# A change to a kernel

A Trainium2 kernel in raw Bass. Each change is traced through the code before it is run; then its result is given, and at the end why.

## The inputs

The reference program's inputs, by name, type and shape:

~~~text
L0_attn_hidden_states: float32 [8, 512, 256]
L0_attn_Wq: float32 [256, 384]
L0_attn_Wk: float32 [256, 384]
L0_attn_Wv: float32 [256, 384]
L0_attn_Wa: float32 [256, 6]
L0_attn_Wb: float32 [256, 6]
L0_attn_Wg: float32 [256, 384]
L0_attn_Wo: float32 [384, 256]
L0_attn_conv_q: float32 [384, 4]
L0_attn_conv_k: float32 [384, 4]
L0_attn_conv_v: float32 [384, 4]
L0_attn_rms_w: float32 [64]
L0_ffn_centroids: float32 [16, 256]
L0_ffn_gate_bias: float32 [16]
L0_ffn_wg_s: float32 [256, 256]
L0_ffn_wu_s: float32 [256, 256]
L0_ffn_wd_s: float32 [256, 256]
L0_ffn_wg: float32 [16, 256, 128]
L0_ffn_wu: float32 [16, 256, 128]
L0_ffn_wd: float32 [16, 128, 256]
L1_attn_W_K: float32 [16, 128, 256]
L1_attn_W_Q: float32 [16, 128, 256]
L1_attn_W_V: float32 [16, 128, 256]
L1_attn_W_O: float32 [256, 2048]
L1_ffn_lut: float32 [16]
L1_ffn_gate_idx: int32 [688, 256]
L1_ffn_up_idx: int32 [688, 256]
L1_ffn_down_idx: int32 [256, 688]
~~~

## The kernel

This version passes the check below. Parts that the changes do not touch are left out, as marked.

~~~python
from contextlib import ExitStack
import math
import numpy as np
import concourse.bass as bass
from concourse import mybir
ALU = mybir.AluOpType
ACT = mybir.ActivationFunctionType
F32 = mybir.dt.float32
F32R = mybir.dt.float32r
BF16 = mybir.dt.bfloat16
I32 = mybir.dt.int32
AX_X = mybir.AxisListType.X
P = 128
NB, T, D = 8, 512, 256
NT = T // P
KD = D // P
HEADS0, PAIRS = 6, 32
ROW = HEADS0 * PAIRS
TAPS = 4
EPS = 1e-5
NEXP, NSHARED = 16, 2
NE = NEXP + NSHARED
SHARED_RATIO = 0.1
NH, DH = 16, 128
NPAIR = NH // 2
QUADS = NH // 4 - 1
# ... lines 27 to 36 stand in the diff
PI_HI = 6.28125
PI_LO = TWO_PI - PI_HI
PI_MAX = 3.1415925
RSQRT_SEED = float(0x5F3759DF)
START = 1
LN_LINKS = 14
NU = NB // 2
UT = 2 * NT
RT = 3
SPLIT_ROW = 1
NTILE = 80
EW = 3 * D
GATHER = 2
EARLY_CHUNKS = 2
EARLY_ENTRIES = (3, 8, 4, 9, 8)
LATE_ENTRIES = 5
INDEX_LOADS = (0, 1, 7, 13, 20, 27)
SCATTERS = (0, 6, 11, 16)
NG = NB * NH
FFN_PARTS = 8
FC = FW // FFN_PARTS
H_STATS3, H_CHAIN3, H_APPLY3, H_TURN3 = 0, 1, 2, 3
H_UNIT = 4
H_GATHER, H_MIX = 0, 5
H_STATS2, H_CHAIN2, H_APPLY2, H_TURN2 = 7, 8, 9, 10
H_DOWN = 11
H_STORE = 13
def two_layer_program(nc, x_in, w0, wab, cw, invf, rmsw, wo0, cent, gbias, wexp, iota16, tri, tileno, wpair, fidx, lut, out):
    ctx = ExitStack()
    with ctx:
        def sb(name, shape, dt=F32):
            return ctx.enter_context(nc.sbuf_tensor(name, shape, dt))
        def sem(name):
            return ctx.enter_context(nc.semaphore(name))
        xsort = nc.dram_tensor("tokens_by_expert", [NTILE * P, D], F32, kind="Internal").ap()
        ysort = nc.dram_tensor("expert_results", [NTILE * P, D], F32, kind="Internal").ap()
        x1 = nc.dram_tensor("x1_between_stages", [NB, T, D], F32, kind="Internal").ap()
        bank = [ctx.enter_context(nc.psum_tensor(f"bank{i}", [P, 512], F32)) for i in range(8)]
        ident = sb("ident", [P, P])
        causal = sb("causal", [P, 2 * P], BF16)
        xs = [sb(f"xs{i}", [P, NT, D]) for i in range(3)]
        xn = sb("xn", [P, NT, D])
        stats = sb("stats", [P, NT, 6])
# ... lines 80 to 83 left out
        luts = sb("luts", [P, LUTN])
# ... lines 85 to 88 left out
        with ExitStack() as first_layer:
            def sa(name, shape, dt=F32):
                return first_layer.enter_context(nc.sbuf_tensor(name, shape, dt))
            with ExitStack() as raw:
                w8raw = raw.enter_context(nc.sbuf_tensor("w8raw", [P, KD, 8, ROW], F32))
            ge_even, go_even = (sa(name, [P, RT, T]) for name in ("ge0", "go0"))
            w8 = [sa(f"w8_{part}", [P, KD, 8, ROW], F32R) for part in ("high", "low")]
            ge_odd, go_odd = (sa(name, [P, RT, T]) for name in ("ge1", "go1"))
            ge, go = [ge_even, ge_odd], [go_even, go_odd]
            ve, vo, sn, cs, al, be = (sa(name, [P, RT, T]) for name in ("ve", "vo", "sn", "cs", "al", "be"))
            sq = [sa(f"sq{i}", [P, 2, T]) for i in range(2)]
            oe, oo = (sa(name, [P, 2, T]) for name in ("oe", "oo"))
            tt = sa("tt", [P, 4, T])
            ang = [sa(f"ang{i}", [P, T]) for i in range(2)]
            turns = [sa(f"turns{i}", [P, T]) for i in range(2)]
            hT2 = [sa(f"hT2_{part}", [P, 2, KD, T], F32R) for part in ("high", "low")]
            xlate = [sa(f"xlate{i}", [P, NT, D]) for i in range(2)]
            xu = [[xs[0], xs[1]], [xs[2], xn], xlate]
            xn1 = [sa(f"xn1{i}", [P, NT, D]) for i in range(2)]
            xm = [sa(f"xm{i}", [P, NT, D]) for i in range(2)]
            hm = sa("hm", [P, 2, KD, T])
            act4 = tt
            sg2 = turns
            wsh = sa("wsh", [P, NSHARED, EW])
            wo_all = sa("wo_all", [P, 2, D])
            wo_rest = sa("wo_rest", [P, 2, D])
            wabs = sa("wabs", [P, KD, 2, HEADS0])
            cws = sa("cws", [P, 2, 4, TAPS])
            invfs = sa("invfs", [P, 1])
            rmsws = sa("rmsws", [P, 2])
            cents = sa("cents", [P, KD, NEXP])
            gbiass = sa("gbiass", [P, UT, NEXP])
            iotas = sa("iotas", [P, UT, NEXP])
            tilenos = sa("tilenos", [P, 1])
            half_pi = sa("half_pi", [P, 1])
            headsum = sa("headsum", [P, 4])
            zero = sa("zero", [P, D])
            before32 = sa("before32", [P, P])
            before = sa("before", [P, P], BF16)
            all_bf = sa("all_bf", [P, P], BF16)
            statsu = [sa(f"statsu{i}", [P, UT, 6]) for i in range(2)]
            mvu = [sa(f"mvu{i}", [P, UT, 2]) for i in range(2)]
            vau, rtu, ryu, nbu = ([sa(f"{name}{i}", [P, UT]) for i in range(2)] for name in ("vau", "rtu", "ryu", "nbu"))
            va48, rt48, ry48 = (sa(name, [P, NT * RT * 4]) for name in ("va48", "rt48", "ry48"))
            rexp = sa("rexp", [P, NT * RT * 4, PAIRS])
            aff, bia, r1, r2, pick, place, lower = (
                sa(name, [P, UT, NEXP]) for name in ("aff", "bia", "r1", "r2", "pick", "place", "lower"))
            picks = sa("picks", [P, UT, NEXP], BF16)
            m1 = sa("m1", [P, UT])
            two = sa("two", [P, UT, 2])
            fill = [sa(f"fill{i}", [P, NEXP]) for i in range(2)]
            ntile = [sa(f"ntile{i}", [P, NEXP]) for i in range(2)]
            need, upto, first, newest, shift, jump, one16 = (
                sa(name, [P, NEXP]) for name in ("need", "upto", "first", "newest", "shift", "jump", "one16"))
# ... lines 143 to 149 stand in the diff
                return experts_pass.enter_context(nc.sbuf_tensor(name, shape, dt))
            xt = [sx(f"xt{i}", [P, 2, D]) for i in range(4)]
            ey = [sx(f"ey{i}", [P, 2, D]) for i in range(4)]
            xT = [sx(f"xT{i}", [P, KD, P]) for i in range(2)]
            esg = [sx(f"esg{i}", [P, P]) for i in range(2)]
            eh = [sx(f"eh{i}", [P, P]) for i in range(2)]
            ehT = [sx(f"ehT{i}", [P, P]) for i in range(2)]
            sx("over_odd_gates", [P, 7 * P])
            wres = sx("wres", [P, NEXP, EW])
            sx("over_scratch", [P, 10 * T])
            equal = [sx(f"equal{i}", [P, LC], BF16) for i in range(2)]
            fidx_bf = [sx(f"fidx_bf{i}", [P, LC], BF16) for i in range(2)]
            fidxs = sx("fidxs", [P, NB, LC], I32)
        def split(name, shape):
            return [sb(f"{name}_{part}", shape, F32R) for part in ("high", "low")]
        fw2 = split("fw2", [P, FW])
        h2 = [split(f"h2{i}", [P, KD, T]) for i in range(2)]
        f2 = split("f2", [P, KD, T])
        yg = sb("yg", [P, NT, 2, D])
        q2 = split("q2", [P, T])
        k2 = split("k2", [P, T])
        v2 = [split(f"v2{i}", [P, NT, 2, DH]) for i in range(2)]
        pr = sb("pr", [P, NT, T])
        p2 = split("p2", [P, 3, T])
        z2 = split("z2", [P, T])
        negmax = sb("negmax", [P, NT])
        rsum = sb("rsum", [P, NT])
        rinv = sb("rinv", [P, NT])
        fsg = [sb(f"fsg{i}", [P, T]) for i in range(2)]
        ft = [sb(f"ft{i}", [P, T]) for i in range(2)]
        wraw = [sb(f"wraw{i}", [P, 6 * D]) for i in range(2)]
        wraw_o = [sb(f"wraw_o{i}", [P, 2, D]) for i in range(2)]
        wqk2 = [split(f"wqk{i}", [P, 2, KD, DH]) for i in range(2)]
        wv2 = [split(f"wv{i}", [P, KD, 2 * DH]) for i in range(2)]
# ... lines 184 to 192 stand in the diff
        s_made2 = sem("consts_selected")
        s_setup = sem("setup_by_vector")
        s_w8h = sem("l0_weights_high")
        s_w8l = sem("l0_weights_split")
        s_x = [sem(f"unit_loaded{i}") for i in range(3)]
        s_x1s = [sem(f"unit_stored{i}") for i in range(3)]
        s_ln1 = sem("unit_ln1_statistics")
        s_xn1 = sem("unit_ln1_normalised")
        s_t1 = sem("unit_ln1_transposed")
        s_hh = sem("unit_input_high")
        s_hl = sem("unit_input_split")
        s_pv = sem("l0_conv_products")
        s_pg = sem("l0_gate_products")
        s_ft = sem("l0_first_taps")
        s_cb = [sem(f"l0_conv{name}_done") for name in ("q", "k", "e", "o")]
        s_n1 = sem("l0_turns_biased")
        s_n = sem("l0_turns")
        s_rng = sem("l0_angle_reduced")
        s_abs = sem("l0_angle_abs")
        s_trig = sem("l0_sin_cos")
        s_gr = sem("l0_gates_read")
        s_ab = sem("l0_alpha_beta")
        s_bm = sem("l0_beta_taken")
        s_scan = sem("l0_scanned")
        s_sq = sem("l0_squares")
        s_gm = sem("l0_gate_taken")
        s_ms = sem("l0_square_sums")
        s_rr = sem("l0_rms")
        s_re = sem("l0_rms_spread")
        s_rT = sem("l0_rms_transposed")
        s_y = sem("l0_gated")
        s_o0 = sem("l0_out_product")
        s_res = sem("l0_residual")
        s_l0 = sem("l0_chain")
        s_ln2 = sem("unit_ln2_statistics")
        s_xm = sem("unit_ln2_normalised")
        s_t2 = sem("unit_ln2_transposed")
        s_hm = sem("unit_router_input")
        s_lg = sem("router_logits")
        s_lgc = sem("router_logits_clamped")
        s_ex = sem("router_exp")
        s_pk = sem("router_picks")
        s_rk = sem("router_ranks")
# ... lines 236 to 305 left out
        s_fg = sem("ffn_gate_product")
        s_fu = sem("ffn_up_product")
        s_fs = sem("ffn_silu")
        s_fm = sem("ffn_activation")
        s_fh = sem("ffn_activation_high")
        s_fa = sem("ffn_activation_split")
# ... lines 312 to 314 left out
        block = ctx.enter_context(nc.Block())
# ... lines 316 to 324 left out
        def row_parts(r):
            if r == SPLIT_ROW:
                return ((slice(0, P), 1, slice(P // 2, ROW)), (slice(0, P // 2), 0, slice(P, ROW)))
            return ((slice(0, P), r // 2, slice(0, P)),)
# ... lines 329 to 340 left out
        def _(sp):
# ... lines 342 to 361 left out
            def load_indices(c):
                if c >= 2:
                    sp.wait_ge(s_lidx, c - 1)
                sp.dma_start(fidxs[:, c, :], fidx[c, :, :]).then_inc(s_fidx[c % 2], 16)
# ... lines 366 to 419 left out
        def _(pool):
# ... lines 421 to 434 left out
            def gate_taken(u, r):
# ... lines 436 to 438 left out
                for gate, scanned in ((ge, oe), (go, oo)):
                    ins = pool.tensor_tensor(gate[u % 2][:, r, :], gate[u % 2][:, r, :], scanned[:, n % 2, :], ALU.mult)
# ... lines 441 to 471 left out
            def low_qk_weights(g, e, r):
                high, low = (w[:].rearrange("p c k n -> p (c k n)") for w in wqk2[e])
                pool.wait_ge(s_wqh, g + 1)
                pool.tensor_tensor(low, wraw[r][:, 2 * e * D:2 * (e + 1) * D], high.bitcast(F32), ALU.subtract
                                   ).then_inc(s_wq, 1)
            def low_v_weights(n, r):
                high, low = (w[:].rearrange("p k n -> p (k n)") for w in wv2[r])
                pool.wait_ge(s_wvh, n + 1)
                pool.tensor_tensor(low, wraw[r][:, 4 * D:6 * D], high.bitcast(F32), ALU.subtract).then_inc(s_wv, 1)
# ... lines 481 to 484 left out
            def low_ffn_weights(n):
                pool.wait_ge(s_fwh, n + 1)
                pool.tensor_tensor(fw2[1][:, n * FC:(n + 1) * FC], fws[:, n * FC:(n + 1) * FC],
# ... lines 488 to 518 left out
        def _(sc):
            sc.wait_ge(s_made2, 4)
            def high(dst, src, done, scale=1.0):
                sc.activation(dst, src, ACT.Copy, scale=scale).then_inc(done, 1)
# ... lines 523 to 530 left out
            def input_high(u):
                for j in range(4):
                    sc.wait_ge(s_t1, 4 * u + j + 1)
                    high(hT2[0][:, j // KD, j % KD, :], bank[j][:], s_hh)
# ... lines 535 to 563 left out
            def gates(u, places):
                for p in places:
# ... lines 566 to 568 left out
                    if quant < 6:
                        dst = (ge, go)[quant - 4][u % 2][:, r, :]
                        sc.activation(dst, src, ACT.Silu).then_inc(s_gr, 1)
# ... lines 572 to 604 left out
            def shared_silu(u, n):
# ... lines 606 to 610 left out
                sc.activation(sg2[n % 2][:], bank[4 + 2 * (n % 2)][:], ACT.Silu).then_inc(s_ss, 1)
            unit_apply(0, 0, xu[0], xn1, s_xn1, s_ln1)
            sc.wait_ge(s_setup, 2)
            high(w8[0][:].rearrange("p k q n -> p (k q n)"), w8raw[:].rearrange("p k q n -> p (k q n)"), s_w8h)
# ... lines 615 to 682 left out
            def tile_silu(t):
# ... lines 684 to 686 left out
                sc.activation(esg[t % 2][:], bank[2 + t % 2][:, 0:P], ACT.Silu).then_inc(s_es, 1)
# ... lines 688 to 702 left out
            def layer_norm_high(n, b, dst, bank0):
                sc.wait_ge(s_hTp[n], b + 1)
                for k in range(KD):
                    high(dst[0][:, k, :], bank[bank0 + k][:], s_hTa[n])
            def high_qk(g):
                sc.wait_ge(s_q, g + 1)
                high(q2[0][:], bank[0][:], s_qh, SCALE)
                sc.wait_ge(s_k, g + 1 + 2 * START)
                high(k2[0][:], bank[1][:], s_kh)
            def high_v(c, src):
                sc.wait_ge(s_v, c + 1 + 3 * START)
                high(v2[c // 2 % 2][0][:, 2 * (c % 2):2 * (c % 2) + 2].rearrange("p t h n -> p (t h n)"), src, s_vh)
            def high_qk_weights(g):
# ... lines 716 to 719 left out
                high(wqk2[e][0][:].rearrange("p c k n -> p (c k n)"), wraw[r][:, 2 * e * D:2 * (e + 1) * D], s_wqh)
            def high_v_weights(n):
# ... lines 722 to 724 left out
                    sc.wait_ge(s_v, 2 * n - 2 + 3 * START)
                high(wv2[r][0][:].rearrange("p k n -> p (k n)"), wraw[r][:, 4 * D:6 * D], s_wvh)
            def high_out_weights(g):
                e, r = g % 2, g // 2 % 2
                sc.wait_ge(s_wro[r], 16 * (g // 4 + 1))
                if g >= 2:
                    sc.wait_ge(s_o, 2 * g - 2 + 3 * START)
                high(wo2[e][0][:], wraw_o[r][:, e, :], s_woh)
            def high_ffn_weights(n):
                if n == 0:
                    sc.wait_ge(s_lut, NB * LUTN)
                high(fw2[0][:, n * FC:(n + 1) * FC], fws[:, n * FC:(n + 1) * FC], s_fwh)
            for t in range(NTILE + 4):
                if t < NTILE:
                    tile_input(t)
                if t >= 5 and t % 2 == 1:
                    store_tiles((t - 5) // 2)
                if 0 <= t - 1 < NTILE:
                    tile_silu(t - 1)
                if 0 <= t - 2 < NTILE:
                    tile_turned(t - 2)
                if 0 <= t - 3 < NTILE:
                    tile_result(t - 3)
                if t == 40:
                    high_qk_weights(0)
                    high_qk_weights(1)
                    high_v_weights(0)
                    high_v_weights(1)
                    high_out_weights(0)
            def softmax(g):
                for n, tiles in enumerate(SCORE_BANKS):
                    sc.wait_ge(s_mx, 3 * g + n + 1)
                    for i in tiles:
                        ins = sc.activation(pr[:, i, 0:(i + 1) * P], score(i), ACT.Exp, bias=negmax[:, i:i + 1],
                                            accum_out=rsum[:, i:i + 1])
                ins.then_inc(s_e, 1)
            def high_probs(g):
                for n in range(3):
                    sc.wait_ge(s_t, 3 * g + n + 1)
                    high(p2[0][:, n, 0:PROB_COLS[n]], bank[2 + n][:, 0:PROB_COLS[n]], s_ph)
            def high_z(g):
                sc.wait_ge(s_z, g + 1)
                high(z2[0][:], bank[0][:], s_zh)
            def silu(b, m):
# ... lines 769 to 780 stand in the diff
            def head(g):
                b, h = divmod(g, NH)
                softmax(g)
                if g + 1 < NG:
                    high_qk(g + 1)
                    high_out_weights(g + 1)
                if b > 0 and H_UNIT < h <= H_UNIT + NM:
                    high_unit(b - 1, h - H_UNIT - 1)
                high_probs(g)
                if g + 2 < NG:
                    high_v(g + 2, bank[5][:])
                    high_qk_weights(g + 2)
                if b > 0 and h == H_TURN3:
                    layer_norm_high(3, b - 1, f2, 6)
                if b > 0 and 0 <= h - H_UNIT < NM:
                    silu(b - 1, h - H_UNIT)
                if b + 1 < NB and h == H_TURN2:
                    layer_norm_high(2, b + 1, h2[(b + 1) % 2], 6)
                if g % 2 and g // 2 + 2 < NG // 2:
                    high_v_weights(g // 2 + 2)
                if g < FFN_PARTS:
                    high_ffn_weights(g)
                high_z(g)
                if b > 0 and h == H_STORE:
                    store_out(b - 1)
            stored(sc)
            layer_norm_high(2, 0, h2[0], 6)
            high_qk(0)
            high_v(0, bank[5][:])
            high_v(1, bank[2][:])
            for g in range(NG):
                head(g)
            last = NB - 1
            layer_norm_high(3, last, f2, 6)
            silu(last, 0)
            for m in range(NM):
                if m + 1 < NM:
                    silu(last, m + 1)
                high_unit(last, m)
            store_out(last)
            for i in range(3):
                sc.wait_ge(s_st2[i], 16 * len(range(i, NB, 3)))
        @block.vector
        def _(v):
# ... lines 825 to 841 left out
            def low(parts, src, done, at=lambda part: part[:], scale=None):
                high_ = at(parts[0]).bitcast(F32)
                if scale is None:
                    v.tensor_tensor(at(parts[1]), src, high_, ALU.subtract).then_inc(done, 1)
                else:
                    v.scalar_tensor_tensor(at(parts[1]), src, scale, high_, ALU.mult, ALU.subtract).then_inc(done, 1)
            def layer_norm_low(n, b, dst, bank0):
                for k in range(KD):
                    v.wait_ge(s_hTa[n], b * KD + k + 1)
                    low(dst, bank[bank0 + k][:], s_hTv[n], lambda part: part[:, k, :])
# ... lines 852 to 870 left out
            def input_low(u):
                for j in range(4):
                    v.wait_ge(s_hh, 4 * u + j + 1)
                    low(hT2, bank[j][:], s_hl, lambda part: part[:, j // KD, j % KD, :])
            def tap(r, quant, s):
                return cws[:, r % 2, quant, TAPS - 1 - s:TAPS - s]
            def conv_rest(dst, src, r, quant, done, count):
                for s in range(1, TAPS):
                    ins = v.scalar_tensor_tensor(dst[:, s:T], src[:, 0:T - s], tap(r, quant, s), dst[:, s:T],
# ... lines 880 to 925 left out
            def gated(u, r):
# ... lines 927 to 929 left out
                for gate in (ge, go):
                    ins = v.tensor_tensor(gate[u % 2][:, r, :], gate[u % 2][:, r, :], src, ALU.mult)
# ... lines 932 to 1012 left out
            def unpack_index(c):
                v.wait_ge(s_fidx[c % 2], 16 * (c // 2 + 1))
                if c >= 2:
                    v.wait_ge(s_leq, LUTN * (c - 1))
                v.tensor_copy(fidx_bf[c % 2][:], fidxs[:, c, :]).then_inc(s_lidx, 1)
            def unpack_equal(c, e):
                n = c * LUTN + e
# ... lines 1020 to 1023 left out
            def unpack_add(c, e):
                n = c * LUTN + e
                dst = fws[:, c * LC:(c + 1) * LC]
# ... lines 1027 to 1033 left out
            unpacked = [0]
            def unpack_to(total):
                for n in range(unpacked[0], total):
                    c, e = divmod(n, LUTN)
# ... lines 1038 to 1041 left out
                unpacked[0] = max(total, unpacked[0])
# ... lines 1043 to 1088 left out
                router_picks(x)
                for n in range(2):
                    shared_product(x, n)
                places(x)
                router_weights(x)
                for n in range(2, 4):
                    shared_product(x, n)
                if y + 1 < NU:
                    input_low(y + 1)
                for ab in range(2):
                    shared_add(x, ab)
            x = NU - 1
            for r in range(RT):
                rotate_scan(x, r)
            unpack_to(sum(EARLY_ENTRIES[:1]))
            rms(x)
            for r in range(RT):
                gated(x, r)
            for ab in range(2):
                unpack_to(sum(EARLY_ENTRIES[:ab + 2]))
                residual(x, ab)
                unit_stats(1, xu[x % 3], ab)
            unit_norm(1, s_ln2)
            unpack_to(sum(EARLY_ENTRIES[:4]))
            router_picks(x)
            shared_product(x, 0)
            places(x)
            router_weights(x)
            for n in range(1, 4):
                shared_product(x, n)
            for ab in range(2):
                shared_add(x, ab)
            v.sem_inc(s_col, 1)
            v.wait_ge(s_rowp, 1)
            v.tensor_copy(expert_row[:], bank[7][0:1, 0:NTILE]).then_inc(s_row, 1)
            def tile_product(t):
                v.wait_ge(s_es, t + 1)
                if t >= 2:
                    v.wait_ge(s_eu, t - 1)
                v.tensor_tensor(eh[t % 2][:], esg[t % 2][:], bank[2 + t % 2][:, P:2 * P], ALU.mult).then_inc(s_ea, 1)
            early = sum(EARLY_ENTRIES)
            unpack_to(early)
            for t in range(NTILE):
# ... lines 1132 to 1137 stand in the diff
                v.wait_ge(s_kh, g + 1)
                low(k2, bank[1][:], s_kl)
            def low_v(c, src):
                v.wait_ge(s_vh, c + 1)
                low(v2[c // 2 % 2], src, s_vl,
                    lambda part: part[:, 2 * (c % 2):2 * (c % 2) + 2].rearrange("p t h n -> p (t h n)"))
            def norm_stats(n, b):
                if n == 2:
                    v.wait_ge(s_mix, 2 * b + 2)
                else:
                    v.wait_ge(s_ob, NH * (b + 1) + START)
                for i in range(NT):
                    ins = v.bn_stats(stats[:, i, :], xs[b % 3][:, i, :])
                ins.then_inc(s_lnc[n], 1)
            def norm_chain(n, b):
                done = [1]
                v.wait_ge(s_lnc[n], b * LN_LINKS + 1)
                def link(ins):
                    done[0] += 1
                    ins.then_inc(s_lnc[n], 1)
                    v.wait_ge(s_lnc[n], b * LN_LINKS + done[0])
                v.tensor_tensor(mv[:, :, 0], stats[:, :, 1], stats[:, :, 4], ALU.add)
                v.tensor_tensor(rt[:, 0:NT], stats[:, :, 1], stats[:, :, 4], ALU.subtract)
                link(v.tensor_tensor(mv[:, :, 1], stats[:, :, 2], stats[:, :, 5], ALU.add))
                v.tensor_scalar(mv[:, :, 0], mv[:, :, 0], 0.5, None, ALU.mult)
                v.tensor_scalar(mv[:, :, 1], mv[:, :, 1], 1.0 / D, EPS, ALU.mult, ALU.add)
                link(v.tensor_tensor(rt[:, 0:NT], rt[:, 0:NT], rt[:, 0:NT], ALU.mult))
                link(v.scalar_tensor_tensor(va[:, 0:NT], rt[:, 0:NT], 0.25, mv[:, :, 1], ALU.mult, ALU.add))
                rsqrt(ry, rt, va, NT, link)
                assert done[0] == LN_LINKS
            def norm_apply(n, b):
                if n == 3:
                    v.wait_ge(s_hTp[2], min(b + 2, NB))
                else:
                    if b >= 2:
                        v.wait_ge(s_hTp[3], b - 1)
                for i in range(NT):
                    ins = v.tensor_scalar(xn[:, i, :], xs[b % 3][:, i, :], mv[:, i, 0:1], ry[:, i:i + 1],
                                          ALU.subtract, ALU.mult)
                ins.then_inc(s_xn[n], 1)
            def score_max(g):
                for n, tiles in enumerate(SCORE_BANKS):
                    v.wait_ge(s_s, 3 * g + n + 1)
                    diagonal = DIAGONALS[n]
                    v.tensor_tensor(diagonal, diagonal, causal[:, 0:diagonal.shape[-1]], ALU.add).then_inc(s_msk, 1)
                    v.wait_ge(s_msk, 3 * g + n + 1)
                    for i in tiles:
                        ins = v.tensor_reduce(negmax[:, i:i + 1], score(i), AX_X, ALU.max, negate=True)
                    ins.then_inc(s_mx, 1)
            def low_probs(g):
                for n in range(3):
                    v.wait_ge(s_ph, 3 * g + n + 1)
                    low(p2, bank[2 + n][:, 0:PROB_COLS[n]], s_pl, lambda part: part[:, n, 0:PROB_COLS[n]])
            def low_z(g):
                v.wait_ge(s_zh, g + 1)
                low(z2, bank[0][:], s_zl)
            def invert_sums(g):
                v.wait_ge(s_ob, g + START)
                v.wait_ge(s_e, g + 1)
                v.reciprocal(rinv[:], rsum[:]).then_inc(s_ri, 1)
            def add_out(g):
                xb = xs[g // NH % 3]
                v.wait_ge(s_ri, g + 1)
                v.wait_ge(s_ob, g + START)
                if g % NH == 0:
                    v.wait_ge(s_xn[2], g // NH + 1)
                for n in range(2):
                    v.wait_ge(s_o, 2 * g + n + 1 + 3 * START)
                    for i in (2 * n, 2 * n + 1):
                        ins = v.scalar_tensor_tensor(xb[:, i, :], bank[6 + n][:, (i % 2) * D:(i % 2 + 1) * D],
                                                     rinv[:, i:i + 1], xb[:, i, :], ALU.mult, ALU.add)
# ... lines 1209 to 1221 stand in the diff
                v.tensor_tensor(x2, bank[6 + n][:], x2, ALU.add).then_inc(s_fadd, 1)
            def head(g):
                b, h = divmod(g, NH)
                score_max(g)
                if g > 0:
                    add_out(g - 1)
                if g + 1 < NG:
                    low_qk(g + 1)
                if b > 0 and H_UNIT < h <= H_UNIT + NM:
                    ffn_low(b - 1, h - H_UNIT - 1)
                low_probs(g)
                invert_sums(g)
                if g + 2 < NG:
                    low_v(g + 2, bank[5][:])
                if b > 0:
                    if h == H_STATS3:
                        norm_stats(3, b - 1)
                    if h == H_CHAIN3:
                        norm_chain(3, b - 1)
                    if h == H_APPLY3:
                        norm_apply(3, b - 1)
                    if h == H_TURN3:
                        layer_norm_low(3, b - 1, f2, 6)
                    if 0 <= h - H_UNIT < NM:
                        ffn_product(b - 1, h - H_UNIT)
                    if 0 <= h - H_DOWN < 2:
                        ffn_add(b - 1, h - H_DOWN)
                if b + 1 < NB:
                    if 0 <= h - H_MIX < 2:
                        mix(b + 1, h - H_MIX)
                    if h == H_STATS2:
                        norm_stats(2, b + 1)
                    if h == H_CHAIN2:
                        norm_chain(2, b + 1)
                    if h == H_APPLY2:
                        norm_apply(2, b + 1)
                    if h == H_TURN2:
                        layer_norm_low(2, b + 1, h2[(b + 1) % 2], 6)
                low_z(g)
            def mix(b, c):
                if c == 0:
                    v.wait_ge(s_x1[b % 3], 16 * (b // 3 + 1))
                    for i in range(NT):
# ... lines 1265 to 1295 left out
            layer_norm_low(3, last, f2, 6)
            ffn_product(last, 0)
            for m in range(NM):
                if m + 1 < NM:
# ... lines 1300 to 1304 left out
        def _(pe):
# ... lines 1306 to 1313 left out
            def parts(pair, at):
                return [at(t) for t in pair]
            def project3(dst, w_at, x):
                for k in range(KD):
                    ins = mm3(dst, [w_at(part, k) for part in range(2)], parts(x, lambda t: t[:, k, :]),
                              k == 0, k == KD - 1)
                return ins
# ... lines 1321 to 1328 left out
            def rows_product(dst, quant, r):
                for at, ab, cols in row_parts(r):
                    for k in range(KD):
                        ins = mm3(dst[at, :], parts(w8, lambda t: t[:, k, quant, cols]),
# ... lines 1333 to 1357 left out
            def rms_turn(u, r):
# ... lines 1359 to 1361 left out
                for i in range(NT):
                    at = (i * RT + r) * 4
                    ins = pe.transpose(bank[(6, 7, 4)[r]][:, i * P:(i + 1) * P],
                                       rexp[:, at:at + 4, :].rearrange("p h c -> p (h c)"), ident[:])
                ins.then_inc(s_rT, 1)
            def out_product(u, ab):
# ... lines 1368 to 1370 left out
                half = slice(ab * P // 2, (ab + 1) * P // 2)
# ... lines 1372 to 1392 left out
            def shared_gate_up(u, n):
# ... lines 1394 to 1399 left out
                for part, done in ((0, s_sg), (1, s_su)):
                    for k in range(KD):
                        at = k * D + part * P
                        ins = mm(bank[b0 + part][:], wsh[:, e, at:at + P], hm[:, ab, k, :], start=(k == 0),
# ... lines 1404 to 1534 left out
            def make_qk(g):
# ... lines 1536 to 1539 left out
                project3(bank[0][:], lambda part, k: wqk2[e][part][:, 0, k, :], h_).then_inc(s_q, 1)
                project3(bank[1][:], lambda part, k: wqk2[e][part][:, 1, k, :], h_).then_inc(s_k, 1)
            def make_v(c, dst):
# ... lines 1543 to 1547 left out
                for i in range(2):
                    for k in range(KD):
                        at = (2 * half + i) * P
                        ins = mm3(dst[:, 2 * i * DH:2 * (i + 1) * DH], parts(h_, lambda t: t[:, k, at:at + P]),
                                  parts(wv2[n % 2], lambda t: t[:, k, :]), k == 0, k == KD - 1)
                ins.then_inc(s_v, 1)
            def turn(n, b):
                pe.wait_ge(s_xn[n], b + 1)
                for k in range(KD):
                    for i in range(NT):
                        ins = pe.transpose(bank[6 + k][:, i * P:(i + 1) * P], xn[:, i, k * P:(k + 1) * P], ident[:])
                ins.then_inc(s_hTp[n], 1)
            def scores(g):
                pe.wait_ge(s_ql, g + 1)
                pe.wait_ge(s_kl, g + 1)
                for tiles in SCORE_BANKS:
                    for i in tiles:
                        ins = mm3(score(i), parts(q2, lambda t: t[:, i * P:(i + 1) * P]),
                            parts(k2, lambda t: t[:, 0:(i + 1) * P]), True, True)
                    ins.then_inc(s_s, 1)
            def transpose_probs(g):
                pe.wait_ge(s_e, g + 1)
                for tiles in PROB_TILES:
                    for j in tiles:
                        n, c = prob_at(j)
                        for i in range(j, NT):
                            at = c + (i - j) * P
                            ins = pe.transpose(bank[2 + n][:, at:at + P], pr[:, i, j * P:(j + 1) * P], ident[:])
                    ins.then_inc(s_t, 1)
            def make_z(g):
                pe.wait_ge(s_vl, 2 * (g // 2) + 2)
                done = 0
                for n, tiles in enumerate(PROB_TILES):
                    pe.wait_ge(s_pl, 3 * g + n + 1)
                    for t_ in tiles:
                        n_, c = prob_at(t_)
                        done += 1
                        ins = mm3(bank[0][:, t_ * P:T], parts(v2[g // 2 % 2], lambda t: t[:, t_, g % 2, :]),
                                  parts(p2, lambda t: t[:, n_, c:c + T - t_ * P]), done == 1, done == NT)
                ins.then_inc(s_z, 1)
            def project_out(g):
                pe.wait_ge(s_wo, g + 1)
                pe.wait_ge(s_zl, g + 1)
                pe.wait_ge(s_ob, g + START)
                for n in range(2):
                    for i in (2 * n, 2 * n + 1):
                        ins = mm3(bank[6 + n][:, (i % 2) * D:(i % 2 + 1) * D],
# ... lines 1595 to 1606 stand in the diff
                pe.wait_ge(s_fa, (b + 1) * NM)
                for i in (2 * n, 2 * n + 1):
                    for m in range(NM):
                        ins = mm3(bank[6 + n][:, (i % 2) * D:(i % 2 + 1) * D],
                                  parts(fa2, lambda t: t[:, m, i * P:(i + 1) * P]), [w[:, m, :] for w in down],
                                  m == 0, m == NM - 1)
                ins.then_inc(s_fd, 1)
            def extra(g):
                b, h = divmod(g, NH)
                if b > 0:
                    if h == H_TURN3:
                        pe.wait_ge(s_ob, g + START)
                        turn(3, b - 1)
                    if 0 <= h - H_UNIT < NM:
                        pe.wait_ge(s_ob, g + START)
                        ffn_unit(b - 1, h - H_UNIT)
                    if 0 <= h - H_DOWN < 2:
                        pe.wait_ge(s_ob, g + START)
                        ffn_down(b - 1, h - H_DOWN)
                if b + 1 < NB and h == H_TURN2:
                    pe.wait_ge(s_ob, g + START)
                    turn(2, b + 1)
            def extra_read(g):
                b, h = divmod(g, NH)
                if b > 0:
                    if h == H_TURN3:
                        pe.wait_ge(s_hTv[3], b * KD)
                    if 0 <= h - H_UNIT < NM:
                        pe.wait_ge(s_fm, (b - 1) * NM + h - H_UNIT + 1)
                    if 0 <= h - H_DOWN < 2:
                        pe.wait_ge(s_fadd, 2 * (b - 1) + h - H_DOWN + 1)
                if b + 1 < NB and h == H_TURN2:
                    pe.wait_ge(s_hTv[2], (b + 2) * KD)
            def head(g):
                if g > 0:
                    extra_read(g - 1)
                    project_out(g - 1)
                if g + 1 < NG:
                    make_qk(g + 1)
                transpose_probs(g)
                if g + 2 < NG:
                    pe.wait_ge(s_vl, g + 2)
                    make_v(g + 2, bank[5])
# ... lines 1650 to 1666 left out
            turn(3, last)
            for m in range(NM):
                if m > 0:
                    pe.wait_ge(s_fm, last * NM + m)
                ffn_unit(last, m)
            pe.wait_ge(s_fm, last * NM + NM)
            for n in range(2):
                ffn_down(last, n)
_OUT = (NB, T, D)
def kernel(**inputs):
    import concourse.bacc as bacc
    from concourse.bass_utils import run_bass_kernel_spmd
    a = {k: np.asarray(v) for k, v in inputs.items()}
    def halves(w, parity):
        return w[..., parity::2]
    def kt(w):
        return w.reshape(KD, P, -1).transpose(1, 0, 2)
    wq, wk, wv, wg = (a["L0_attn_W" + c] for c in "qkvg")
    w0 = np.stack([halves(wq, 0), halves(wk, 0), halves(wv, 0), halves(wv, 1), halves(wg, 0), halves(wg, 1)], 1)
    w0 = kt(w0.reshape(D, -1)).reshape(P, KD, 6, ROW)
    wab = kt(np.concatenate([a["L0_attn_Wa"], a["L0_attn_Wb"]], 1)).reshape(P, KD, 2, HEADS0)
    cq, ck, cv = (a["L0_attn_conv_" + c].T for c in "qkv")
    cw = np.stack([halves(cq, 0), halves(ck, 0), halves(cv, 0), halves(cv, 1)])
    cw = np.stack([cw[..., :P], np.tile(cw[..., P:], 2)])
    cw = cw.transpose(3, 0, 1, 2)
    invf = np.tile((1.0 / 10000.0 ** (np.arange(0, 64, 2, dtype=np.float32) / np.float32(64))).astype(np.float32), 4)
    rw = np.tile(a["L0_attn_rms_w"].reshape(PAIRS, 2), (4, 1))
    wo0 = a["L0_attn_Wo"].reshape(ROW, 2, D)
    cent = kt(a["L0_ffn_centroids"].T)
    gb = np.tile(a["L0_ffn_gate_bias"], (P, UT, 1))
    gate = np.concatenate([a["L0_ffn_wg"], a["L0_ffn_wg_s"].reshape(D, NSHARED, P).transpose(1, 0, 2)])
    up = np.concatenate([a["L0_ffn_wu"], a["L0_ffn_wu_s"].reshape(D, NSHARED, P).transpose(1, 0, 2)])
    down = np.concatenate([a["L0_ffn_wd"], a["L0_ffn_wd_s"].reshape(NSHARED, P, D)])
    def ekt(w):
        return w.reshape(NE, KD, P, P).transpose(0, 2, 1, 3).reshape(NE, P, D)
    gate_up = np.stack([ekt(gate).reshape(NE, P, KD, P), ekt(up).reshape(NE, P, KD, P)], 3).reshape(NE, P, 2 * D)
    wexp = np.concatenate([gate_up, down], 2)
    tri = np.triu(np.ones((P, P), np.float32), 1)
    tileno = np.arange(P, dtype=np.float32)[:, None]
    iota = np.tile(np.arange(NEXP, dtype=np.float32), (P, UT, 1))
    wq1, wk1, wv1 = (a["L1_attn_W_" + c] for c in "QKV")
    qk = np.stack([wq1, wk1], 1).reshape(NPAIR, 2, 2, DH, KD, P).transpose(0, 5, 1, 2, 4, 3).reshape(NPAIR, P, -1)
    vw = wv1.reshape(NPAIR, 2, DH, KD, P).transpose(0, 4, 3, 1, 2).reshape(NPAIR, P, -1)
# ... lines 1710 to 1719 stand in the diff
    named = dict(x=x, w0=w0, wab=wab, cw=cw, invf=invf[:, None], rmsw=rw, wo0=wo0, cent=cent,
                 gbias=gb, wexp=wexp, iota=iota, tri=tri, tileno=tileno, wpair=wpair, fidx=fidx, lut=lut)
    nc = bacc.Bacc("TRN2", target_bir_lowering=False, num_devices=1)
    arrays, args = {}, []
    for name, arr in named.items():
        arr = np.ascontiguousarray(arr)
        arrays[f"in_{name}"] = arr
        args.append(nc.dram_tensor(f"in_{name}", arr.shape, mybir.dt.from_np(arr.dtype), kind="ExternalInput").ap())
    args.append(nc.dram_tensor("out_x", _OUT, F32, kind="ExternalOutput").ap())
    two_layer_program(nc, *args)
    r = run_bass_kernel_spmd(nc, [arrays], core_ids=[0])
    return r.results[0]["out_x"]
~~~

## The check

Each version is built for the chip and then run in the instruction-level simulator with its race detector on. The run must end, and the outputs must be finite and agree with the reference within bounds. A version can fail by a data race, a semaphore race, a deadlock, NaN or inf, wrong values, a read of memory that it has not written, or a refusal by the build. The simulator fills memory that was never written with NaN and refuses most reads of bytes that still belong to an earlier tile.

## Change 1, to the kernel above

~~~diff
--- before.py
+++ after.py
@@ -27,10 +27,11 @@
 SCALE = 1.0 / math.sqrt(DH)
 NEG = -1e10
 INTER = 688
-INTER_PAD = -(-INTER // P) * P
-NM = INTER_PAD // P
+NFULL = INTER // P
+REST = INTER - NFULL * P
+NM = NFULL + 1
 LUTN = 16
-FW = KD * INTER_PAD * 2 + NM * D
+FW = KD * (2 * NFULL + 1) * P + NM * D
 LC = FW // NB
 TWO_PI = 2 * math.pi
 ROUND = 1.5 * 2.0 ** 23
@@ -143,7 +144,7 @@
             free_tile = sa("free_tile", [P, 1])
             found = sa("found", [P, 1])
         with ExitStack() as unpacked:
-            fws = unpacked.enter_context(nc.sbuf_tensor("fws", [P, FW], F32))
+            fws = unpacked.enter_context(nc.sbuf_tensor("fws", [P, FW + KD * P], F32))
         fa2 = [sb(f"fa2_{part}", [P, NM, T], F32R) for part in ("high", "low")]
         with ExitStack() as experts_pass:
             def sx(name, shape, dt=F32):
@@ -184,9 +185,10 @@
         wo2 = [split(f"wo{i}", [P, D]) for i in range(2)]
         def ffn_weights(part):
             w = fw2[part]
-            return (w[:, 0:KD * INTER_PAD].rearrange("p (k n) -> p k n", k=KD),
-                    w[:, KD * INTER_PAD:2 * KD * INTER_PAD].rearrange("p (k n) -> p k n", k=KD),
-                    w[:, 2 * KD * INTER_PAD:].rearrange("p (m n) -> p m n", m=NM))
+            at = [0, KD * NFULL * P, 2 * KD * NFULL * P, KD * (2 * NFULL + 1) * P, FW]
+            views = [w[:, a:b] for a, b in zip(at, at[1:])]
+            return [view.rearrange("p (k n) -> p k n", k=KD) for view in views[:3]] + [
+                views[3].rearrange("p (m n) -> p m n", m=NM)]
         s_const = sem("first_weights_loaded")
         s_const2 = sem("consts_loaded")
         s_made = sem("consts_made")
@@ -769,12 +771,14 @@
                 sc.wait_ge(s_fg, b * NM + m + 1)
                 if b * NM + m >= 2:
                     sc.wait_ge(s_fm, b * NM + m - 1)
-                sc.activation(fsg[m % 2][:], bank[6][:], ACT.Silu).then_inc(s_fs, 1)
+                used = slice(0, P if m < NFULL else P // 2)
+                sc.activation(fsg[m % 2][used, :], bank[6][used, :], ACT.Silu).then_inc(s_fs, 1)
             def high_unit(b, m):
                 sc.wait_ge(s_fm, b * NM + m + 1)
                 if m == 0 and b >= 1:
                     sc.wait_ge(s_fd, 2 * b)
-                high(fa2[0][:, m, :], ft[m % 2][:], s_fh)
+                used = slice(0, P if m < NFULL else P // 2)
+                high(fa2[0][used, m, :], ft[m % 2][used, :], s_fh)
             def store_out(b):
                 sc.wait_ge(s_fadd, 2 * b + 2)
                 sc.dma_start(rows(out[b, :, :]), xs[b % 3][:]).then_inc(s_st2[b % 3], 16)
@@ -1132,6 +1136,8 @@
                 tile_product(t)
                 unpack_to(early + (t + 1) * (NB * LUTN - LATE_ENTRIES - early) // NTILE)
             unpack_to(NB * LUTN)
+            for part in fa2:
+                v.memset(part[P // 2:P, NFULL, :].bitcast(F32), 0.0)
             def low_qk(g):
                 v.wait_ge(s_qh, g + 1)
                 low(q2, bank[0][:], s_ql, scale=SCALE)
@@ -1209,13 +1215,19 @@
                 ins.then_inc(s_ob, 1)
             def ffn_product(b, m):
                 v.wait_ge(s_fs, b * NM + m + 1)
-                v.wait_ge(s_fu, b * NM + m + 1)
+                if m < NFULL:
+                    v.wait_ge(s_fu, b * NFULL + m + 1)
                 if b * NM + m >= 2:
                     v.wait_ge(s_fa, b * NM + m - 1)
-                v.tensor_tensor(ft[m % 2][:], fsg[m % 2][:], bank[7][:], ALU.mult).then_inc(s_fm, 1)
+                if m < NFULL:
+                    v.tensor_tensor(ft[m % 2][:], fsg[m % 2][:], bank[7][:], ALU.mult).then_inc(s_fm, 1)
+                else:
+                    v.tensor_tensor(ft[m % 2][0:P // 2, :], fsg[m % 2][0:P // 2, :], bank[6][P // 2:P, :],
+                                    ALU.mult).then_inc(s_fm, 1)
             def ffn_low(b, m):
                 v.wait_ge(s_fh, b * NM + m + 1)
-                low(fa2, ft[m % 2][:], s_fa, lambda part: part[:, m, :])
+                used = slice(0, P if m < NFULL else P // 2)
+                low(fa2, ft[m % 2][used, :], s_fa, lambda part: part[used, m, :])
             def ffn_add(b, n):
                 v.wait_ge(s_fd, 2 * b + n + 1)
                 x2 = xs[b % 3][:, 2 * n:2 * n + 2, :].rearrange("p n d -> p (n d)")
@@ -1595,12 +1607,15 @@
                                   parts(z2, lambda t: t[:, i * P:(i + 1) * P]), parts(wo2[g % 2], lambda t: t[:]),
                                   True, True)
                     ins.then_inc(s_o, 1)
-            gate, up, down = zip(ffn_weights(0), ffn_weights(1))
+            gate, up, rest, down = zip(ffn_weights(0), ffn_weights(1))
             def ffn_unit(b, m):
                 if b == 0 and m == 0:
                     pe.wait_ge(s_fw, FFN_PARTS)
                 if m == 0:
                     pe.wait_ge(s_hTv[3], (b + 1) * KD)
+                if m == NFULL:
+                    project3(bank[6][:], lambda part, k: rest[part][:, k, :], f2).then_inc(s_fg, 1)
+                    return
                 project3(bank[6][:], lambda part, k: gate[part][:, k, m * P:(m + 1) * P], f2).then_inc(s_fg, 1)
                 project3(bank[7][:], lambda part, k: up[part][:, k, m * P:(m + 1) * P], f2).then_inc(s_fu, 1)
             def ffn_down(b, n):
@@ -1710,10 +1725,12 @@
     ow = a["L1_attn_W_O"].reshape(D, NPAIR, 2, DH).transpose(1, 3, 2, 0).reshape(NPAIR, P, -1)
     wpair = np.concatenate([qk, vw, ow], 2)
     gi, ui, di = (a[f"L1_ffn_{n}_idx"] for n in ("gate", "up", "down"))
-    def padded(idx):
-        return np.concatenate([idx, np.full((INTER_PAD - INTER, D), LUTN, idx.dtype)])
-    fidx = np.concatenate([kt(padded(gi).T).reshape(P, -1), kt(padded(ui).T).reshape(P, -1),
-                           padded(di.T).reshape(NM, P, D).transpose(1, 0, 2).reshape(P, -1)], 1)
+    def padded(idx, n):
+        return np.concatenate([idx, np.full((n - len(idx), D), LUTN, idx.dtype)])
+    full = slice(0, NFULL * P)
+    rest = np.concatenate([padded(idx[NFULL * P:], P // 2) for idx in (gi, ui)])
+    fidx = np.concatenate([kt(gi[full].T).reshape(P, -1), kt(ui[full].T).reshape(P, -1), kt(rest.T).reshape(P, -1),
+                           padded(di.T, NM * P).reshape(NM, P, D).transpose(1, 0, 2).reshape(P, -1)], 1)
     fidx = fidx.reshape(P, NB, LC).transpose(1, 0, 2)
     lut = np.tile(a["L1_ffn_lut"], (P, 1))
     x = a["L0_attn_hidden_states"]
~~~

### Trace

1. The hunks, in order.
 - Constants: INTER = 688, so NFULL = 5, REST = 48 and NM = 6 (unchanged). FW goes from 2·768·2 + 1536 = 4608 to 2·11·128 + 1536 = 4352. LC and FC go from 576 to 544.
 - `fws` is [P, FW + KD*P] = [P, 4608], the old size.
 - `ffn_weights` now gives four views: gate, up, rest, down.
 - `silu` and `high_unit` use 64 partitions at m = 5.
 - Vector memsets `fa2[...][64:128, 5, :]` once, after `unpack_to(NB * LUTN)`.
 - `ffn_product` at m = 5 reads `bank[6]` twice over (through fsg, and rows 64 to 127) and skips s_fu; `ffn_low` uses 64 partitions.
 - `ffn_unit` at m = 5 makes one product into bank 6, with no s_fu increment.
 - Host: `fidx` is packed in the new layout.

2. Do the host columns match the device views? The device offsets are at = [0, 1280, 2560, 2816, 4352]. The host gives gate 2·640 = 1280, up 1280, rest kt([256, 128]) = 256, down 6·256 = 1536, for a sum of 4352 = 8·544. `rest` stacks 64 gate rows (48 real, 16 of index LUTN), then 64 up rows. So output partitions 0 to 63 of the product are gate and 64 to 127 are up, as `silu` and `ffn_product` read them. The layouts agree.

3. Semaphore counts. s_fg: 6 per block, `b * NM + m + 1` holds. s_fu: 5 per block; the Vector wait is `b * NFULL + m + 1`, so b = 0, m = 4 waits 5; b = 1, m = 0 waits 6; b = 7, m = 4 waits 40 of 40. s_fm, s_fs, s_fh and s_fa still rise once per m. For the FFN units `extra_read` waits s_fm only. The counts close.

4. Bank 6 at m = 5: TensorE writes, then s_fg; ScalarE reads rows 0 to 63, then s_fs; Vector waits `s_fs >= b*NM + m + 1` and reads rows 64 to 127. s_fs follows s_fg, so the missing s_fu wait loses no ordering. The next writer of bank 6 waits s_fm through `extra_read`, or through the tail's `pe.wait_ge(s_fm, last * NM + NM)`. No two engines meet in the bank.

5. Operands of that product: output and fsg start at partition 0 in SBUF, the other input at partition 64 in PSUM. It has a single PSUM tensor input, and a single SBUF tensor input, so the Trainium skill's page on VectorE, whose hang rule needs two SBUF tensor inputs from different quadrants, does not apply. The matmul has 128 stationary columns and 512 moving columns, one bank. Legal.

6. Does `ffn_down` read unwritten rows? It reads all 128 partitions of `fa2[:, 5, i*P:(i+1)*P]`; rows 64 to 127 are now written only by the memset, rows 0 to 63 by `high_unit` and `ffn_low`. The memset therefore supplies zeros, and the padded down rows are also zero weights. That covers initialisation, provided the bytes belong to fa2 at that time.

7. Whose bytes are those when the memset runs? `with ExitStack() as unpacked:` contains only the `fws` line, and `fa2` is allocated after it exits. The space of fws is released first, so fa2 is laid from the same start; the kernel overlays buffers in this style throughout (`w8raw` under the even gates, `over_odd_gates`, `over_scratch`). Counting from that start: fws is 4608·4 = 18432 bytes, of which 17408 hold indices' weights. fa2 high is 6·512·4 = 12288 bytes, at 0 to 12288; fa2 low is at 12288 to 24576. Chunk 5 of high is bytes 10240 to 12288, which is fws elements 2560 to 3071. Chunk 5 of low is 22528 to 24576, beyond fws.

8. Is fws finished with at the memset? Its readers after the unpacking are `high(fw2[0][:, n * FC:(n + 1) * FC], fws[:, ...], s_fwh)` on ScalarE and `low_ffn_weights` on GpSimd. The ScalarE calls sit in `head(g)` under `if g < FFN_PARTS`, so g = 0 to 7, after `softmax(g)`. For n = 4 the columns are 2176 to 2719 and for n = 5 they are 2720 to 3263; both ranges include elements of 2560 to 3071. So fws is live through head 7. In the earlier arrangement fa2 is first written by `high_unit(0, 0)` at g = 16 + 5, well after that; the new memset is the first fa2 write that comes before.

9. Which happens first? Vector issues the memset after `unpack_to(NB * LUTN)` and before every `score_max`. ScalarE's `softmax(4)` waits `s_mx >= 3*4 + 1`, raised by Vector reductions of head 4, long behind the memset on a queue the PSUM page of the Trainium skill calls strict FIFO. So ScalarE reads the zeros for n = 4 and 5. The s_lut wait in `high_ffn_weights(0)` admits heads only after unpacking and does not put these reads ahead of the memset. GpSimd waits s_fwh and reads the same zeros.

10. What is lost? Partitions 64 to 127 of columns 2560 to 2815 (the rest view, both k) and of 2816 to 3071 (down, m = 0). Contraction rows 64 to 127 and 192 to 255 of the last 48 gate and up channels vanish, as do intermediate channels 64 to 127 in the down projection. High reads zero and low becomes 0 − 0. Everything remains finite, and the error reaches the second layer's FFN output in every batch.

11. Could the memset instead show as a race? Its overlap with `unpack_add` writes (chunks c = 4 and 5, elements 2176 to 3263) is on the same engine, likely covered by Vector's waits on `s_lut` in the later entries. The low chunk lies over the high w8 half, whose products Vector consumed in the last unit. The ScalarE reads lie behind s_mx, as step 9 shows. No unordered cross-engine pair appears in the printed lines; the bodies of `unpack_add` are left out.

12. Space: fws keeps its old size, smaller than fa2's 24576 bytes, and `equal`, `fidx_bf`, `fidxs` shrink with LC. No growth.

13. Weighing: the counts, banks and layout hold. The memset into fa2 destroys fws columns that are still to be split into fw2, and this happens on every schedule. A race report on the same bytes is the lesser possibility. The version is expected to end with finite, wrong outputs.

Verdict before the run: it gives wrong values (chance of passing: 5 in 100).

### Result

The version read memory that it had not written, or went out of bounds.

~~~text
RuntimeError: Attempt to read data for sbuf tensor fws (id: 109) accessed memory that's potentially conflicting with
  - fa2_high (line 69, 
~~~

## Trying a fix

Steps 7 to 9 found this: the refused `fws` read meets the `fa2_high` bytes that the early memset claimed; the message is cut after `line 69`. The zeros must follow the last `fws` read of the same bytes yet precede `ffn_down`. `ffn_low(0, NFULL)` lies between, behind waits already present.

~~~diff
--- before.py
+++ after.py
@@ -1137,6 +1137,4 @@
                 unpack_to(early + (t + 1) * (NB * LUTN - LATE_ENTRIES - early) // NTILE)
             unpack_to(NB * LUTN)
-            for part in fa2:
-                v.memset(part[P // 2:P, NFULL, :].bitcast(F32), 0.0)
             def low_qk(g):
                 v.wait_ge(s_qh, g + 1)
@@ -1228,4 +1226,7 @@
                 v.wait_ge(s_fh, b * NM + m + 1)
                 used = slice(0, P if m < NFULL else P // 2)
+                if b == 0 and m == NFULL:
+                    for part in fa2:
+                        v.memset(part[P // 2:P, NFULL, :].bitcast(F32), 0.0)
                 low(fa2, ft[m % 2][used, :], s_fa, lambda part: part[used, m, :])
             def ffn_add(b, n):
~~~

`ffn_unit(0, 0)` waits for `s_fw` at 8, likely raised by the Pool splits, which follow ScalarE's through `s_fwh`. The chain through `s_fg`, `s_fs`, `s_fm` and `s_fh` puts the memset after them. The following `low` raises `s_fa`, so `ffn_down` sees the zeros. No count or space changes. The remaining risk is a fault in the mixed-partition product on `bank[6]`, never reached in the failed run; its counts and layout check out. Chance of passing: 87 in 100.

The patched version passed the check.

The run confirms the placement: the check passes with the zeros written in `ffn_low(0, NFULL)`; the patched version was not run on a chip. It cures the fault without a new wait, and gives up no part of the change. That Pool raises `s_fw` was a guess at left-out lines. Another way, not tried, is to let `ffn_down` contract only partitions 0 to 63 at m = 5, without the memset.

## Why change 1 failed

The check decides by ownership of bytes: once a later tensor has been written over bytes of an earlier one, most reads of those bytes that name the earlier one are refused, whatever they would return. Before the change the first `fa2` write was `high_unit(0, 0)` in head 21, behind the `s_fw` wait in `ffn_unit`. On a chip (not run) the failing version would put zeros in place of weights, so its values would be wrong there too.

The trace in hindsight. The mechanism was found; the forecast outcome was wrong. Step 9 let the reads go through ("So ScalarE reads the zeros"), step 10 followed the zeros to the output, "Everything remains finite", and step 13 ranked only a race beside wrong values. It was assumed without a check that the simulator lets ScalarE read `fws` after `fa2` has been written over it. The check's refusal rule should have raised the question, since steps 7 to 9 had already put two live names on the same bytes. The refusal stops the run at the read, before any value is compared.

Step 11 is loose in one phrase, "whose products Vector consumed": `gates` on ScalarE reads the gate products of `w8`. Its conclusion stands, since a matmul whose product has been read has finished with its weights. The offsets in step 7, the column ranges for n = 4 and 5 and the first `fa2` write in step 8 hold. So do steps 2 to 5 on layout, counts and bank 6, which the patched version leaves as they were and which passed.

To carry over. When a write to a buffer that reuses released space is added or moved earlier, find the last use of the same bytes by the earlier tenant on every engine and place the write behind it. If it comes before a read of them, expect this simulator to refuse the read before wrong values can be compared.
